# A change to a kernel

A Trainium2 kernel in raw Bass. Each change is traced through the code before it is run; then its result is given, and at the end why.

## The inputs

From the reference program:

~~~python
kernel_name = 'mk_decoder_postln_d2_seqx_r4_55b4b3'
~~~

The reference program's inputs, by name, type and shape:

~~~text
x: float32 [4, 512, 512]
ctx_512: float32 [4, 64, 128]
L0_attn_Wq: float32 [512, 512]
L0_attn_Wv: float32 [512, 512]
L0_attn_Wg: float32 [512, 512]
L0_attn_Wo: float32 [512, 512]
L0_attn_beta: float32 [16]
L0_attn_ln_g: float32 [512]
L0_attn_ln_b: float32 [512]
L0_xattn_Wq: float32 [512, 512]
L0_xattn_Wkv_expand: float32 [1024, 128]
L0_xattn_Wout: float32 [512, 512]
L0_ffn_W_up: float32 [2048, 512]
L0_ffn_W_gate: float32 [2048, 512]
L0_ffn_W_down: float32 [512, 2048]
L1_attn_w_q: float32 [512, 512]
L1_attn_w_kv: float32 [64, 512]
L1_attn_w_proj: float32 [512, 512]
L1_attn_b_proj: float32 [512]
L1_xattn_Wq: float32 [2048, 512]
L1_xattn_w_kc_q: float32 [16, 128, 384]
L1_xattn_w_kc_kv: float32 [16, 128, 128]
L1_xattn_W_qr: float32 [16, 384, 64]
L1_xattn_W_kr: float32 [16, 128, 64]
L1_xattn_Wo: float32 [512, 2048]
L1_ffn_router_gate: float32 [8, 512]
L1_ffn_expert_gate_up: float32 [8, 512, 512]
L1_ffn_expert_down: float32 [8, 256, 512]
~~~

## The kernel

This version passes the check below. Parts that the changes do not touch are left out, as marked.

~~~python
from contextlib import ExitStack, contextmanager
import numpy as np
import concourse.bass as bass
from concourse import mybir
F32, F16, BF16, U32 = mybir.dt.float32, mybir.dt.float16, mybir.dt.bfloat16, mybir.dt.uint32
ALU = mybir.AluOpType
ACT = mybir.ActivationFunctionType
AX = mybir.AxisListType
P = 128
B, S, D = 4, 512, 512
KC = D // P
ST = S // P
NT = B * ST
# ... lines 14 to 16 left out
FE = 2048
EPS = 1e-5
MAGIC = 1.5 * 2 ** 23
WS = 64.0
BQ_SCALE = HD ** -0.5 / WS
class Tally:
    def __init__(self, engine, sem):
        self.engine, self.sem, self.base, self.count = engine, sem, 0, 0
# ... lines 25 to 29 left out
    def link(self, ins):
        self.note(ins)
        self.settle()
    @contextmanager
    def loop(self, start, end, per):
        before = self.base + self.count
        with self.engine.Fori(start, end) as i:
            self.base, self.count = i * per + (before - start * per), 0
            yield i
            assert self.count == per, (self.count, per)
        self.base, self.count = before + (end - start) * per, 0
def build(nc, io):
# ... lines 42 to 46 left out
    def sem(name):
        return ctx.enter_context(nc.semaphore(name))
    with ctx:
        resid = at("resid", 0, [NT, D], F32)
# ... lines 51 to 57 left out
        cols = at("cols", 65.25, [16], F32)
# ... lines 59 to 66 left out
        tern_scale, tern_inv = tern[:, 0, :], tern[:, 1, :]
        banks = ctx.enter_context(nc.psum_tensor("banks", [P, 8, 512], F32))
# ... lines 69 to 74 left out
        tabs_in = sem("tabs_in")
        TABS_B, TABS_D, TABS_E, TABS_F = 16 * 2, 16 * 6, 16 * 10, 16 * 12
# ... lines 77 to 90 left out
        ln_lo = sem("ln_lo")
# ... lines 92 to 96 left out
        def vector_stats(vec, step, tile):
            vec.nop(nofuse=True)
            step.link(nc.vector.bn_stats(bn_raw[:, :], resid[:, tile, :]))
            vec.nop(nofuse=True)
            step.link(nc.vector.bn_aggr(bn_mv[:, :], bn_raw[:, :]))
            nc.vector.tensor_scalar(ln_stat[:, tile, :], bn_mv[:, :], 1.0, None, ALU.mult).then_inc(ln_stats, 1)
        def vector_norm(vec, step, u):
            vec.wait_ge(ln_devs, u + 1)
            step.link(nc.vector.reciprocal(ln_inv[:, :], ln_dev[:, :]))
            def pair(i):
                for j in range(2):
# ... lines 108 to 111 left out
                    nc.vector.tensor_scalar(xn[j][:, :], resid[:, tile, :], ln_stat[:, tile, 0:1],
                                            ln_inv[:, bass.ds(tile, 1)], ALU.subtract, ALU.mult).then_inc(ln_norm, 1)
                for j in range(2):
                    n, tile = 16 * u + 2 * i + j, 2 * i + j
                    vec.wait_ge(ln_hi, n + 1)
                    nc.vector.tensor_tensor(
                        xT_lo[:, :, bass.ts(tile, P)], banks[:, 6 + j, :].rearrange("p (c t) -> p c t", c=KC),
                        xT_hi[:, :, bass.ts(tile, P)], ALU.subtract).then_inc(ln_lo, 1)
            turns(lambda a, b: step.loop(a, b, 0), pair, u)
        def scalar_norm(act, u):
            act.wait_ge(ln_stats, NT * (u + 1))
# ... lines 123 to 130 left out
        def tensor_norm(pe, u):
            def pair(i):
                for j in range(2):
                    n = 16 * u + 2 * i + j
                    pe.wait_ge(ln_norm, n + 1)
                    if u or not isinstance(i, int):
                        pe.wait_ge(ln_lo, n - 1)
# ... lines 138 to 141 left out
        def pool_norm(pool, u, bias=None):
            def pair(i):
                for j in range(2):
                    pool.wait_ge(ln_norm, 16 * u + 2 * i + j + 1)
                    if bias is None:
                        nc.gpsimd.tensor_copy(resid[:, 2 * i + j, :], xn[j][:, :]).then_inc(ln_kept, 1)
                    else:
                        nc.gpsimd.tensor_tensor(resid[:, 2 * i + j, :], xn[j][:, :], bias, ALU.add).then_inc(ln_kept, 1)
# ... lines 150 to 183 left out
        def sync_start(sp):
            sp.dma_start(cols[:, :], io["cols"]).then_inc(cols_in, 16)
# ... lines 186 to 191 left out
            sp.dma_start(resid[:, :, :], io["x"].rearrange("(t p) d -> p t d", p=P)).then_inc(resid_in, 16)
# ... lines 193 to 266 left out
        def scalar_a(act):
# ... lines 268 to 272 left out
            def magnitudes(c, slot):
                act.wait_ge(raw_in[slot], 16 * (c // 2 + 3))
# ... lines 275 to 299 left out
        def vector_a(vec, step):
# ... lines 301 to 310 left out
            def centre(b):
                vec.wait_ge(a_mean, b + 1)
                for m in range(KC):
                    nc.vector.tensor_tensor(a_y[:, b % 2, m, :], a_y[:, b % 2, m, :], banks[:, 6, :],
                                            ALU.subtract).then_inc(a_cent, 1)
# ... lines 316 to 328 left out
            def added(b):
                for t in range(ST):
                    vec.wait_ge(a_out, ST * b + t + 1)
                    vector_added(b * ST + t, banks[:, 6 + t % 2, :])
# ... lines 333 to 357 left out
            nc.vector.reciprocal(tern_inv, tern_scale).then_inc(tern_ready, 1)
# ... lines 359 to 361 left out
        def pool_split(pool, step, n, width, hi, lo, done, scale=WS):
            slot = raw[n % 2][:, 0:width]
# ... lines 364 to 366 left out
            nc.gpsimd.tensor_tensor(lo, slot, hi, ALU.subtract).then_inc(done, 1)
# ... lines 368 to 428 left out
        def sync_b(sp):
            sp.wait_ge(a_zlo, KC * B)
            sp.dma_start(ctx_raw[:, :, :, :], io["ctx2"]).then_inc(tabs_in, 16)
            sp.dma_start(causal64[:, :], io["causal64"]).then_inc(tabs_in, 16)
        def pool_b(pool, step):
            pool.wait_ge(tabs_in, TABS_B)
# ... lines 435 to 438 left out
        def tensor_b(pe):
# ... lines 440 to 486 left out
            def batch(b):
                first = isinstance(b, int)
                pe.wait_ge(ln_lo, NT * 0 + ST * (b + 1))
                if not first:
                    pe.wait_ge(b_cent, ST * b)
                keys_values(b)
                if not first:
                    pe.wait_ge(b_olo, KC * b)
                queries(b)
                pe.wait_ge(b_kvlo, 6 * (b + 1))
                pe.wait_ge(b_qlo, KC * (b + 1))
                scores(b, 0)
                scores(b, 1)
                if not first:
                    out(b - 1)
                    pe.wait_ge(b_added, ST * b)
                turned(b, 0)
                pe.wait_ge(b_cent, ST * b + 1)
                scores(b, 2)
                turned(b, 1)
                pe.wait_ge(b_cent, ST * b + 2)
                scores(b, 3)
                turned(b, 2)
                turned(b, 3)
                values(b)
            pe.wait_ge(w_b, 6)
            pe.wait_ge(ln_lo, NT)
# ... lines 514 to 517 left out
        def scalar_b(act):
            def batch(b):
# ... lines 520 to 525 left out
                for a in range(2):
                    r = slice(64 * a, 64 * a + 64)
                    nc.scalar.mul(vbd_hi[r, :, a, :], banks[r, 5, :].rearrange("p (c a d) -> p c a d", a=2, d=HD)[:, :, a, :],
                                  1 / WS).then_inc(b_kvhi, 1)
                for m in range(KC):
                    act.wait_ge(b_q, KC * b + m + 1)
                    nc.scalar.mul(bq_hi[:, m, :], banks[:, m, :], BQ_SCALE).then_inc(b_qhi, 1)
# ... lines 533 to 535 left out
                def high(t):
                    act.wait_ge(b_pt, ST * b + t + 1)
                    nc.scalar.copy(pt_hi[:, :, bass.ts(t, P)], turn_banks(t)).then_inc(b_pthi, 1)
# ... lines 539 to 550 left out
                more = not isinstance(b, int)
# ... lines 552 to 575 left out
            batch(0)
            with act.Fori(1, B) as b:
                batch(b)
        def vector_b(vec, step):
            def added(b):
                for t in range(ST):
                    tile = b * ST + t
                    vec.wait_ge(b_out, tile + 1)
                    nc.vector.scalar_tensor_tensor(out=resid[:, tile, :], in0=banks[:, 2 + t % 2, :], scalar=1 / WS,
                                                   in1=resid[:, tile, :], op0=ALU.mult, op1=ALU.add)\
                        .then_inc(b_added, 1)
                    vec.wait_ge(b_added, tile + 1)
                    vector_stats(vec, step, tile)
            def batch(b):
                for i in range(4):
                    r = slice(HD * i, HD * i + HD)
                    vec.wait_ge(b_kvhi, 6 * (b + 1))
                    nc.vector.scalar_tensor_tensor(
                        out=kbd_lo[r, :, i, :], in0=banks[r, 4, 0:256].rearrange("p (m l) -> p m l", m=KC), scalar=1 / WS,
                        in1=kbd_hi[r, :, i, :], op0=ALU.mult, op1=ALU.subtract).then_inc(b_kvlo, 1)
                for a in range(2):
                    r = slice(64 * a, 64 * a + 64)
                    nc.vector.scalar_tensor_tensor(
                        out=vbd_lo[r, :, a, :], in0=banks[r, 5, :].rearrange("p (c a d) -> p c a d", a=2, d=HD)[:, :, a, :],
                        scalar=1 / WS, in1=vbd_hi[r, :, a, :], op0=ALU.mult, op1=ALU.subtract).then_inc(b_kvlo, 1)
                for m in range(KC):
                    vec.wait_ge(b_qhi, KC * b + m + 1)
                    nc.vector.scalar_tensor_tensor(out=bq_lo[:, m, :], in0=banks[:, m, :], scalar=BQ_SCALE,
                                                   in1=bq_hi[:, m, :], op0=ALU.mult, op1=ALU.subtract).then_inc(b_qlo, 1)
# ... lines 605 to 611 left out
                def low(t):
                    vec.wait_ge(b_pthi, ST * b + t + 1)
                    nc.vector.tensor_tensor(pt_lo[:, :, bass.ts(t, P)], turn_banks(t), pt_hi[:, :, bass.ts(t, P)],
                                            ALU.subtract).then_inc(b_ptlo, 1)
# ... lines 616 to 619 left out
                more = not isinstance(b, int)
                soft(0)
                soft(1)
                if more:
                    added(b - 1)
                low(0)
                soft(2)
                if more:
                    cut(0)
                    cut(1)
                low(1)
                soft(3)
                low(2)
                low(3)
                if more:
                    cut(2)
                    cut(3)
                for m in range(KC):
                    vec.wait_ge(b_ohi, KC * b + m + 1)
                    nc.vector.tensor_tensor(bo_lo[:, m, :], banks[:, m, :], bo_hi[:, m, :], ALU.subtract)\
# ... lines 640 to 644 left out
            vec.wait_ge(tabs_in, TABS_B)
            vec.wait_ge(ln_kept, NT)
            batch(0)
            with step.loop(1, B, 1 + 4 * 3 + 2 * ST) as b:
                batch(b)
            added(B - 1)
        EC = FE // P
# ... lines 652 to 662 left out
        c_added = sem("c_added")
        def tensor_c(pe):
            def up_gate(b, e, j):
                n = EC * b + e
                for w, used, done in ((0, c_act, c_up), (1, c_prod, c_gate)):
                    pe.wait_ge(used, n + 1)
                    out = banks[:, 2 * (j % 2) + w, :]
                    for k in range(KC):
                        nc.tensor.matmul(out, wc[:, KC * w + k, bass.ts(e, P)], xT_hi[:, k, bass.ts(b, S)],
                                         start=k == 0, stop=False)
                        last = nc.tensor.matmul(out, wc[:, KC * w + k, bass.ts(e, P)], xT_lo[:, k, bass.ts(b, S)],
                                                start=False, stop=k == KC - 1)
# ... lines 675 to 701 stand in the diff
                act.wait_ge(c_prod, n + 1)
                nc.scalar.activation(c_silu[:, j % 2, :], banks[:, 2 * (j % 2), :], ACT.Silu,
                                     scale=tern_scale[:, 0:1]).then_inc(c_act, 1)
            def high(n, j):
                act.wait_ge(c_prod, n + 3)
                act.wait_ge(c_down, n + 1)
                nc.scalar.copy(ch_hi[:, j % 2, :], c_hid[:, j % 2, :]).then_inc(c_hi, 1)
            act.sem_inc(c_act, 2)
# ... lines 710 to 718 stand in the diff
                vec.wait_ge(c_act, n + 3)
                nc.vector.scalar_tensor_tensor(out=c_hid[:, j % 2, :], in0=banks[:, 2 * (j % 2) + 1, :],
                                               scalar=tern_scale[:, 1:2], in1=c_silu[:, j % 2, :],
                                               op0=ALU.mult, op1=ALU.mult).then_inc(c_prod, 1)
            def low(n, j):
                vec.wait_ge(c_hi, n + 1)
                nc.vector.tensor_tensor(ch_lo[:, j % 2, :], c_hid[:, j % 2, :], ch_hi[:, j % 2, :], ALU.subtract)\
                    .then_inc(c_lo, 1)
# ... lines 727 to 748 stand in the diff
        wd_lo = at("wd_lo", 191, [2, KC, D], F16)
        wdk_hi = at("wdk_hi", 199, [KC, P], F16)
        wdk_lo = at("wdk_lo", 200, [KC, P], F16)
        wdv_hi = at("wdv_hi", 201, [KC, HD], F16)
# ... lines 753 to 800 left out
        BLOCKS = ((0, 0, 3, 0), (1, 1, 3, 0), (2, 0, 2, 0), (2, 0, 0, 384), (3, 1, 2, 0), (3, 1, 0, 384),
                  (4, 0, 1, 0), (4, 1, 1, 256))
        def prob_block(slot, a, j):
            bank, _, _, first = next(x for x in BLOCKS if x[1] == a and x[2] == ST - 1 - j)
            return d_prob[:, slot, bank, first:first + (ST - j) * P]
        def above(n, least):
            return not isinstance(n, int) or n >= least
# ... lines 808 to 811 left out
        def rotated_before(b, m):
            n = 5 * b + (3, 4, 6, 7)[m]
            return min(n, 5 * B) if isinstance(n, int) else n
        def sync_d(sp):
            sp.wait_ge(b_olo, KC * B)
            for dst, src in ((xpos[:, :, :], "xpos"), (bias_d[:, :], "bias_d"), (d_one[:, :], "d_one")):
                sp.dma_start(dst, io[src]).then_inc(tabs_in, 16)
            sp.wait_ge(b_out, NT)
            sp.dma_start(swap16[:, :], io["swap16"]).then_inc(tabs_in, 16)
# ... lines 821 to 826 left out
        def pool_weights_d(pool, step):
# ... lines 828 to 839 left out
            pool.wait_ge(tabs_in, TABS_D)
            for slot in range(2):
                nc.gpsimd.tensor_copy(d_ks[96:P, slot, :, :],
                                      d_one[96:P, :].unsqueeze(2).to_broadcast([HD, KV, S])).then_inc(w_d, 1)
                pool.wait_ge(w_d, 8 + slot)
        def pool_zero_d(pool):
            pool.wait_ge(d_proj, 1)
            pool.wait_ge(ln_kept, 3 * NT)
            nc.gpsimd.memset(d_qs[96:P, :, :], 0.0).then_inc(w_d, 1)
            pool.wait_ge(w_d, 10)
        def sync_stack(sp):
            with sp.Fori(0, B) as b:
# ... lines 852 to 860 left out
        def tensor_d(pe):
# ... lines 862 to 931 left out
            def unit(b, m):
                u, first, final = KC * b + m, isinstance(b, int) and b == 0, isinstance(b, int) and b == B - 1
# ... lines 934 to 965 left out
            pe.wait_ge(tabs_in, TABS_D)
            pe.wait_ge(ln_lo, 3 * NT)
# ... lines 968 to 986 left out
        def scalar_d(act):
            def copied(b, i):
# ... lines 989 to 992 left out
                nc.scalar.mul(d_raw[:, :], banks[:, 1, :], 1 / WS).then_inc(d_rawd, 1)
            def high(b, i):
                act.wait_ge(d_rotd, 5 * b + i + 1)
                if i >= 2:
                    act.wait_ge(d_stack[(i - 2) % 2], stacked(b, i - 2))
                elif above(b, 1):
                    act.wait_ge(d_stack[1], stacked(b - 1, KC - 1))
                nc.scalar.copy(dr_hi[:, :], d_rot[:, :]).then_inc(d_rhi, 1)
# ... lines 1001 to 1021 left out
            def unit(b, m):
                u, final = KC * b + m, isinstance(b, int) and b == B - 1
                coming, keys_too = not (final and m >= 2), m == 1 and not final
                cb, cm = next_unit(b, m, 2)
                row_of_maxima(u, m)
                if m == 2 and not final:
                    high(b + 1, 0)
                    keys(b + 1)
                if m == 0:
                    values(b)
                if coming:
                    copied(cb, cm + 1)
                for i in range(10):
                    exps(u, i)
                    if i == 2 and coming:
                        high(cb, cm + 1)
                    if i == 5 and keys_too:
                        copied(b + 1, 0)
                    if i == 6 and above(u, 1):
                        divided(*last_unit_of(b, m))
# ... lines 1042 to 1054 left out
        def vector_d(vec, step):
# ... lines 1056 to 1072 left out
            def low(b, i):
                vec.wait_ge(d_rhi, 5 * b + i + 1)
                if i == 0:
                    rows, shape = slice(2 * HD, 3 * HD), [HD, KV, S]
                    nc.vector.tensor_tensor(d_ks[rows, b % 2, :, :], d_rot[rows, :].unsqueeze(1).to_broadcast(shape),
                                            dr_hi[rows, :].unsqueeze(1).to_broadcast(shape), ALU.subtract).then_inc(d_klo, 1)
                else:
                    nc.vector.tensor_tensor(dr_lo[:, :], d_rot[:, :], dr_hi[:, :], ALU.subtract).then_inc(d_rlo, 1)
# ... lines 1081 to 1107 left out
            def added(b, t):
                tile = ST * b + t
                vec.wait_ge(d_out, tile + 1)
                nc.vector.scalar_tensor_tensor(out=resid[:, tile, :], in0=banks[:, 1, :], scalar=1 / WS,
                                               in1=resid[:, tile, :], op0=ALU.mult, op1=ALU.add).then_inc(d_added, 1)
                vec.wait_ge(d_added, 1 + tile + 1)
                vector_stats(vec, step, tile)
            def unit(b, m):
                u, final = KC * b + m, isinstance(b, int) and b == B - 1
# ... lines 1117 to 1146 left out
            vec.wait_ge(tabs_in, TABS_D)
            vec.wait_ge(ln_kept, 3 * NT)
# ... lines 1149 to 1171 left out
        W_Q, W_KCQ, W_QR, W_KR = 0, 1024, 2048, 2432
# ... lines 1173 to 1239 left out
        def sync_e(sp):
            sp.wait_ge(w_d, 4)
            sp.wait_ge(d_proj, 1)
            for dst, src in ((e_ctx[:, :, :, :], "e_ctx"), (e_ktab[:, :], "e_ktab"), (e_cos[:, :, :], "e_cos"),
                             (e_sin[:, :, :], "e_sin")):
                sp.dma_start(dst, io[src]).then_inc(tabs_in, 16)
# ... lines 1246 to 1251 left out
        def scalar_item(act, group, q):
            act.wait_ge(e_in[q % 2], 16 * (2 * group + q // 2 + 1))
            act.nop(nofuse=True)
            nc.scalar.mul(ew_hi[:, group % 2, q, :], e_raw[:, q % 2, :], WS).then_inc(e_whi, 1)
# ... lines 1256 to 1272 left out
        def tensor_e(pe):
# ... lines 1274 to 1279 left out
            def query(hp, b, a):
                for k in range(KC):
                    first = W_Q + k * 2 * P + a * P
# ... lines 1283 to 1285 left out
            def big(hp, b, a):
# ... lines 1287 to 1290 left out
                for c in range(4):
                    first = W_KCQ + a * 4 * P + c * P
# ... lines 1293 to 1295 left out
            def keys_side(hp, b):
                for c in range(QC):
                    first = W_QR + c * P
# ... lines 1299 to 1312 left out
            def turn(u):
# ... lines 1314 to 1325 left out
            def unit(hp, b):
                u = B * hp + b
                later = [not isinstance(u, int) or u >= n for n in range(4)]
                if b == 0:
                    pe.wait_ge(e_wlo, 4 * (hp + 1))
                    keys(hp)
                if later[1]:
                    pe.wait_ge(e_gd, u)
                query(hp, b, 0)
                if later[3]:
                    pe.wait_ge(e_ptlo, u - 2)
                query(hp, b, 1)
                if later[1]:
                    scores(u - 1)
                big(hp, b, 0)
                pe.wait_ge(e_krlo, 2 * (hp + 1))
                keys_side(hp, b)
                if later[2]:
                    pe.wait_ge(e_qlo, 2 * u + 2)
                    back(u - 2)
                big(hp, b, 1)
                if later[1]:
                    turn(u - 1)
            def product(h, j):
                pe.wait_ge(e_mlo, h + 1)
                hi, lo = ew_hi[:, (h // 4) % 2, j, :], ew_lo[:, (h // 4) % 2, j, :]
                mm3(pe, banks[:, j, :], hi[:, 0:P], lo[:, 0:P], hi[:, P:ITEM], lo[:, P:ITEM], True, True).then_inc(e_m, 1)
            pe.wait_ge(e_zeroed, 2)
            pe.wait_ge(e_kblo, 1)
            pe.wait_ge(ln_lo, 4 * NT)
            for b in range(B):
                unit(0, b)
            with pe.Fori(1, PAIRS) as hp:
                for b in range(B):
                    unit(hp, b)
# ... lines 1361 to 1364 left out
            turn(last_unit)
            pe.wait_ge(e_ptlo, last_unit)
            back(last_unit)
            for g in range(HEADS // 4):
                pe.wait_ge(e_wlo, 4 * (PAIRS + g + 1))
                for j in range(4):
                    product(4 * g + j, j)
            pe.wait_ge(e_mlo, 4 + HEADS)
            pe.wait_ge(e_ptlo, PAIRS * B)
            with pe.Fori(0, B) as b:
# ... lines 1375 to 1392 left out
        def scalar_e(act):
            def keys(hp):
                act.wait_ge(e_kr, hp + 1)
                act.nop()
                for a in range(2):
                    r = slice(64 * a, 64 * a + 64)
                    nc.scalar.mul(kr_hi[r, :, a, :], banks[r, 7, 0:B * LK].rearrange("p (b l) -> p b l", b=B), 1 / WS)\
                        .then_inc(e_krhi, 1)
            def query(u, a):
                act.wait_ge(e_q, 2 * u + a + 1)
                nc.scalar.mul(eq_hi[:, a, :], banks[:, 4 + a, :], 1 / WS).then_inc(e_qhi, 1)
# ... lines 1404 to 1409 left out
            def high(hp, b):
                act.wait_ge(e_back, B * hp + b + 1)
                act.nop(nofuse=True)
                nc.scalar.copy(ept_hi[:, hp, bass.ts(b, S)], banks[:, 5, :]).then_inc(e_pthi, 1)
            def unit(hp, b):
                u = B * hp + b
                later = [not isinstance(u, int) or u >= n for n in range(3)]
                if b == 0:
                    keys(hp)
                query(u, 0)
                query(u, 1)
                if later[1]:
                    scores(u - 1)
                act.wait_ge(e_gp, u + 1)
                nc.scalar.mul(e_g[:, :, :, :], banks[:, 4, 0:QC * P].rearrange("p (c a l) -> p c a l", a=2, l=LK),
                              1 / WS ** 2).then_inc(e_gd, 1)
                if later[2]:
                    high(*ago(hp, b, 2))
                scalar_item(act, hp + 1, b)
                if later[1]:
                    exps(u - 1)
            act.wait_ge(d_out, NT)
# ... lines 1432 to 1436 left out
            for b in range(B):
                unit(0, b)
            with act.Fori(1, PAIRS) as hp:
                for b in range(B):
                    unit(hp, b)
            last_unit = PAIRS * B - 1
            scores(last_unit)
            high(PAIRS - 1, B - 2)
            exps(last_unit)
            high(PAIRS - 1, B - 1)
            act.wait_ge(e_rot, 4 * PAIRS * B)
            for g in range(HEADS // 4):
# ... lines 1449 to 1453 left out
                for j in range(4):
                    h = 4 * g + j
                    act.wait_ge(e_m, h + 1)
                    nc.scalar.mul(em_hi[:, h, :], banks[:, j, :], 1 / WS).then_inc(e_mhi, 1)
            with act.Fori(0, B) as b:
                nc.scalar.copy(kb_hi[:, :], kvr_hi[:, b, :]).then_inc(e_kbhi, 1)
                act.wait_ge(e_out, 1 + ST * b)
# ... lines 1461 to 1466 stand in the diff
                    r = slice(64 * a, 64 * a + 64)
                    vec.wait_ge(e_krhi, 2 * hp + 2)
                    nc.vector.scalar_tensor_tensor(
                        out=kr_lo[r, :, a, :], in0=banks[r, 7, 0:B * LK].rearrange("p (b l) -> p b l", b=B),
                        scalar=1 / WS, in1=kr_hi[r, :, a, :], op0=ALU.mult, op1=ALU.subtract).then_inc(e_krlo, 1)
            def query(u, a):
                vec.wait_ge(e_qhi, 2 * u + a + 1)
                nc.vector.scalar_tensor_tensor(out=eq_lo[:, a, :], in0=banks[:, 4 + a, :], scalar=1 / WS,
                                               in1=eq_hi[:, a, :], op0=ALU.mult, op1=ALU.subtract).then_inc(e_qlo, 1)
            def rotate(u, a):
                n = 2 * u + a
                vec.wait_ge(e_big, n + 1)
                if not isinstance(u, int) or u:
                    vec.wait_ge(e_s, u)
                nc.vector.tensor_tensor(e_p[:, a, :, :], banks[:, 0:QC, :], e_cos[:, :, :], ALU.mult).then_inc(e_rot, 1)
                if not isinstance(n, int) or n:
                    vec.wait_ge(e_pd, QC * n)
                nc.vector.tensor_tensor(e_t2[:, :, :], banks[:, 1:QC + 1, :], e_sin[:, :, :], ALU.mult).then_inc(e_rot, 1)
            def low(hp, b):
                vec.wait_ge(e_pthi, B * hp + b + 1)
                nc.vector.tensor_tensor(ept_lo[:, hp, bass.ts(b, S)], banks[:, 5, :], ept_hi[:, hp, bass.ts(b, S)],
                                        ALU.subtract).then_inc(e_ptlo, 1)
            def soft(u):
# ... lines 1490 to 1495 left out
                if not isinstance(u, int) or u:
                    vec.wait_ge(e_back, u)
                nc.vector.tensor_tensor(probs, scores, top.unsqueeze(2).to_broadcast([P, groups, LK]), ALU.subtract)\
# ... lines 1499 to 1504 left out
            def unit(hp, b):
                u = B * hp + b
                later = [not isinstance(u, int) or u >= n for n in range(3)]
                if b == 0:
                    keys(hp)
                query(u, 0)
                query(u, 1)
                rotate(u, 0)
                if later[2]:
                    low(*ago(hp, b, 2))
                vector_item(vec, hp + 1, b)
                rotate(u, 1)
                if later[1]:
                    soft(u - 1)
            vec.wait_ge(tabs_in, TABS_E)
# ... lines 1520 to 1526 left out
            nc.vector.tensor_tensor(kvr_lo[:, :, :], kvr[:, :, :], kvr_hi[:, :, :], ALU.subtract).then_inc(e_kblo, 1)
            vec.wait_ge(e_zeroed, 2)
            vec.wait_ge(ln_kept, 4 * NT)
            for b in range(B):
                unit(0, b)
            with step.loop(1, PAIRS, 3 * B) as hp:
                for b in range(B):
                    unit(hp, b)
            last_unit = PAIRS * B - 1
            low(PAIRS - 1, B - 2)
            soft(last_unit)
            low(PAIRS - 1, B - 1)
            vec.sem_inc(e_mlo, 4)
            vec.sem_inc(e_added, ST)
            for g in range(HEADS // 4):
                if g + 1 < HEADS // 4:
                    for j in range(4):
                        vector_item(vec, PAIRS + g + 1, j)
                for j in range(4):
                    h = 4 * g + j
# ... lines 1547 to 1558 stand in the diff
                    nc.vector.scalar_tensor_tensor(out=resid[:, tile, :], in0=banks[:, 4 + t, :], scalar=1 / WS,
# ... lines 1560 to 1565 stand in the diff
        FW = GU + EM * D
        f_raw = at("f_raw", 71, [2, FW], F32)
        f_w = at("f_w", 162, [2, 2, FW], F16)
        f_rraw = at("f_rraw", 186, [KC, 32], F32)
        f_rhi = at("f_rhi", 186.5, [KC, 32], F16)
        f_rlo = at("f_rlo", 186.75, [KC, 32], F16)
        f_iota = at("f_iota", 65.75, [EXPERTS], F32)
# ... lines 1573 to 1575 left out
        fh_lo = at("fh_lo", 110, [2, EM, S], F16)
        f_prob = at("f_prob", 114, [NT, EXPERTS], F32)
        f_cand = at("f_cand", 114.5, [NT, EXPERTS], F32)
        f_one = at("f_one", 115, [2, NT, EXPERTS], F32)
        f_take = at("f_take", 116, [NT, EXPERTS], F32)
# ... lines 1581 to 1587 stand in the diff
        f_gate = sem("f_gate")
        f_up = sem("f_up")
        f_act = sem("f_act")
        f_prod = sem("f_prod")
        f_hi = sem("f_hi")
        f_lo = sem("f_lo")
        f_down = sem("f_down")
        f_added = sem("f_added")
        def sync_f(sp):
            sp.dma_start(f_iota[:, :], io["f_iota"]).then_inc(tabs_in, 16)
            sp.wait_ge(e_z, PAIRS * B)
            for j in range(2):
                sp.dma_start(f_raw[:, j, :], io["wf"][j]).then_inc(f_in[j], 16)
# ... lines 1601 to 1621 stand in the diff
                for half, done, used in ((0, f_gate, f_act), (1, f_up, f_prod)):
                    if not isinstance(n, int) or n >= EM:
                        pe.wait_ge(used, n - EM + 1)
                    for k in range(KC):
                        w = bass.ds(k * 2 * EI + half * EI + m * P, P)
                        last = mm3(pe, banks[:, 2 * m + half, :], f_w[:, e % 2, 0, w], f_w[:, e % 2, 1, w],
                                   xT_hi[:, k, bass.ts(b, S)], xT_lo[:, k, bass.ts(b, S)], k == 0, k == KC - 1)
                    last.then_inc(done, 1)
            def down(e, b):
                u = B * e + b
                pe.wait_ge(f_lo, EM * (u + 1))
                for t in range(ST):
                    if not isinstance(u, int) or u:
                        pe.wait_ge(f_added, NT + ST * (u - 1) + t + 1)
                    for m in range(EM):
                        w = bass.ds(GU + m * D, D)
                        last = mm3(pe, banks[:, 4 + t, :], fh_hi[:, b % 2, m, bass.ts(t, P)], fh_lo[:, b % 2, m, bass.ts(t, P)],
                                   f_w[:, e % 2, 0, w], f_w[:, e % 2, 1, w], m == 0, m == EM - 1)
# ... lines 1640 to 1651 stand in the diff
                    mm3(pe, banks[:, 4, bass.ts(tile, 32)], xT_hi[:, k, bass.ts(tile, P)], xT_lo[:, k, bass.ts(tile, P)],
                        f_rhi[:, k, :], f_rlo[:, k, :], k == 0, k == KC - 1)
            for k in range(KC):
                last = mm3(pe, banks[:, 4, bass.ts(NT - 1, 32)], xT_hi[:, k, bass.ts(NT - 1, P)],
                           xT_lo[:, k, bass.ts(NT - 1, P)], f_rhi[:, k, :], f_rlo[:, k, :], k == 0, k == KC - 1)
            last.then_inc(f_logit, 1)
            for b in range(B):
                if b == 1:
                    pe.wait_ge(f_lcent, 1)
                unit(0, b)
            with pe.Fori(1, EXPERTS) as e:
                for b in range(B):
                    unit(e, b)
            down(EXPERTS - 1, B - 1)
        def scalar_f(act):
            def unit(e, b):
                u = B * e + b
                for m in range(EM):
                    act.wait_ge(f_gate, EM * u + m + 1)
                    if not isinstance(u, int) or u:
                        act.wait_ge(f_prod, EM * (u - 1) + m + 1)
                    nc.scalar.activation(f_silu[:, m, :], banks[:, 2 * m, :], ACT.Silu, scale=1 / WS).then_inc(f_act, 1)
                    act.wait_ge(f_prod, EM * u + m + 1)
                    if not isinstance(u, int) or u >= 2:
                        act.wait_ge(f_down, ST * (u - 1))
# ... lines 1677 to 1687 stand in the diff
                return v.unsqueeze(2).to_broadcast(shape)
            def choose(i):
                top = f_top[:, i, :]
                step.link(nc.vector.tensor_reduce(top, f_prob[:, :, :], AX.X, ALU.max))
                step.link(nc.vector.tensor_tensor(f_cand[:, :, :], f_prob[:, :, :], over_e(top), ALU.is_equal))
                step.link(nc.vector.scalar_tensor_tensor(
                    out=f_cand[:, :, :], in0=f_cand[:, :, :], scalar=-float(EXPERTS),
# ... lines 1695 to 1697 left out
            def route():
                logits = banks[:, 4, :].rearrange("p (t e) -> p t e", e=32)[:, :, 0:EXPERTS]
                vec.wait_ge(f_logit, 1)
                step.link(nc.vector.tensor_reduce(f_col[:, :], logits, AX.X, ALU.max))
                nc.vector.tensor_tensor(f_prob[:, :, :], logits, over_e(f_col[:, :]), ALU.subtract).then_inc(vec_step, 1)
                step.count += 1
                step.settle()
                nc.vector.tensor_scalar(f_prob[:, :, :], f_prob[:, :, :], 1 / WS, None, ALU.mult).then_inc(f_lcent, 1)
# ... lines 1706 to 1719 left out
                step.link(nc.vector.tensor_scalar(f_take[:, :, :], f_take[:, :, :], 1 / WS ** 2, None, ALU.mult))
            def hidden(e, b):
                u = B * e + b
                for m in range(EM):
# ... lines 1724 to 1726 left out
                    if not isinstance(u, int) or u:
# ... lines 1728 to 1731 left out
                    nc.vector.tensor_tensor(fh_lo[:, b % 2, m, :], f_h[:, m, :], fh_hi[:, b % 2, m, :], ALU.subtract)\
                        .then_inc(f_lo, 1)
            def added(e, b):
                for t in range(ST):
                    n, tile = ST * (B * e + b) + t, b * ST + t
                    vec.wait_ge(f_down, n + 1)
                    vec.wait_ge(f_added, n + 1)
                    nc.vector.scalar_tensor_tensor(out=resid[:, tile, :], in0=banks[:, 4 + t, :],
                                                   scalar=f_take[:, tile, bass.ds(e, 1)], in1=resid[:, tile, :],
# ... lines 1741 to 1757 stand in the diff
                vector_stats(vec, step, tile)
            vec.wait_ge(ln_devs, 6)
            step.link(nc.vector.reciprocal(ln_inv[:, :], ln_dev[:, :]))
            with step.loop(0, NT, 0) as tile:
                nc.vector.tensor_scalar(resid[:, tile, :], resid[:, tile, :], ln_stat[:, tile, 0:1],
                                        ln_inv[:, bass.ds(tile, 1)], ALU.subtract, ALU.mult).then_inc(ln_norm, 1)
# ... lines 1764 to 1766 left out
        def _(sp):
# ... lines 1768 to 1776 left out
            with sp.Fori(1, 6) as i:
# ... lines 1778 to 1784 left out
            with sp.Fori(1, 6) as i:
# ... lines 1786 to 1793 left out
            for i in range(B):
                sp.wait_ge(ln_norm, NT * 5 + ST * (i + 1))
                sp.dma_start(out[:, ST * i:ST * i + ST, :], resid[:, ST * i:ST * i + ST, :]).then_inc(stored, 16)
            sp.wait_ge(stored, 16 * B)
        @block.gpsimd
        def _(pool):
# ... lines 1800 to 1807 left out
            pool_norm(pool, 1)
            pool_weights_d(pool, step)
            pool.wait_ge(tabs_in, TABS_D)
            pool_norm(pool, 2, bias_d[:, :])
# ... lines 1812 to 1823 stand in the diff
            scalar_a(act)
            scalar_norm(act, 0)
            scalar_b(act)
            scalar_norm(act, 1)
# ... lines 1828 to 1834 left out
            act.wait_ge(ln_stats, NT * 6)
# ... lines 1836 to 1866 left out
def layout(x, ctx_512, L0_attn_Wq, L0_attn_Wv, L0_attn_Wg, L0_attn_Wo, L0_attn_beta, L0_attn_ln_g, L0_attn_ln_b,
# ... lines 1868 to 1877 left out
    cols = np.zeros((P, 16), f)
    cols[:, 0] = EPS
    cols[:, 13], cols[:, 14] = MAGIC, -MAGIC
    cols[:, 1:5] = np.repeat(np.asarray(L0_attn_beta), HD).reshape(KC, P).T
    cols[:, 5:9] = np.asarray(L0_attn_ln_g).reshape(KC, P).T
    cols[:, 9:13] = np.asarray(L0_attn_ln_b).reshape(KC, P).T
# ... lines 1884 to 1957 left out
~~~

## The check

Each version is built for the chip and then run in the instruction-level simulator with its race detector on. The run must end, and the outputs must be finite and agree with the reference within bounds. A version can fail by a data race, a semaphore race, a deadlock, NaN or inf, wrong values, a read of memory that it has not written, or a refusal by the build. The simulator fills memory that was never written with NaN and refuses most reads of bytes that still belong to an earlier tile.

## Change 1, to the kernel above

~~~diff
--- before.py
+++ after.py
@@ -675,27 +675,34 @@
                     last.then_inc(done, 1)
             def down(b, q, j, first, final):
                 pe.wait_ge(c_lo, EC * b + 4 * q + j + 1)
+                if first:
+                    pe.wait_ge(c_added, ST * (b + 1))
                 for t in range(ST):
                     nc.tensor.matmul(banks[:, 4 + t, :], ch_hi[:, j % 2, bass.ts(t, P)], wc[:, 8 + q, bass.ts(j, D)],
                                      start=first, stop=False)
                     last = nc.tensor.matmul(banks[:, 4 + t, :], ch_lo[:, j % 2, bass.ts(t, P)], wc[:, 8 + q, bass.ts(j, D)],
                                             start=False, stop=final)
                 last.then_inc(c_down, 1)
-            def four(b, q, first, final):
+            def batch(b):
+                pe.wait_ge(ln_lo, NT + ST * (b + 1))
                 for j in range(4):
-                    up_gate(b, 4 * q + j, j)
-                    if j == 1 and first:
-                        pe.wait_ge(c_added, ST * (b + 1))
+                    up_gate(b, j, j)
                     if j:
-                        down(b, q, j - 1, first and j == 1, False)
-                down(b, q, 3, False, final)
+                        down(b, 0, j - 1, j == 1, False)
+                    elif not isinstance(b, int):
+                        down(b - 1, EC // 4 - 1, 3, False, True)
+                with pe.Fori(1, EC // 4) as q:
+                    for j in range(4):
+                        up_gate(b, 4 * q + j, j)
+                        if j:
+                            down(b, q, j - 1, False, False)
+                        else:
+                            down(b, q - 1, 3, False, False)
             pe.wait_ge(w_c, 12)
-            with pe.Fori(0, B) as b:
-                pe.wait_ge(ln_lo, NT + ST * (b + 1))
-                four(b, 0, True, False)
-                with pe.Fori(1, 3) as q:
-                    four(b, q, False, False)
-                four(b, 3, False, True)
+            batch(0)
+            with pe.Fori(1, B) as b:
+                batch(b)
+            down(B - 1, EC // 4 - 1, 3, False, True)
         def scalar_c(act):
             def silu(n, j):
                 act.wait_ge(c_up, n + 1)
@@ -710,9 +717,7 @@
             with act.Fori(0, B * EC // 4) as q:
                 for j in range(4):
                     silu(4 * q + j, j)
-                    if j:
-                        high(4 * q + j - 1, j - 1)
-                high(4 * q + 3, 3)
+                    high(4 * q + j, j)
         def vector_c(vec, step):
             def product(n, j):
                 vec.wait_ge(c_gate, n + 1)
@@ -727,22 +732,36 @@
             vec.wait_ge(ln_kept, 2 * NT)
             vec.sem_inc(c_prod, 2)
             vec.sem_inc(c_added, ST)
-            with step.loop(0, B, 2 * ST) as b:
-                with vec.Fori(0, EC // 4) as q:
-                    n = EC * b + 4 * q
-                    for j in range(4):
-                        product(n + j, j)
-                        if j:
-                            low(n + j - 1, j - 1)
-                    low(n + 3, 3)
+            def added(b):
                 vec.wait_ge(c_down, EC * (b + 1) + 2)
                 for t in range(ST):
-                    tile = b * ST + t
-                    nc.vector.scalar_tensor_tensor(out=resid[:, tile, :], in0=banks[:, 4 + t, :],
-                                                   scalar=tern_scale[:, 2:3], in1=resid[:, tile, :],
+                    nc.vector.scalar_tensor_tensor(out=resid[:, b * ST + t, :], in0=banks[:, 4 + t, :],
+                                                   scalar=tern_scale[:, 2:3], in1=resid[:, b * ST + t, :],
                                                    op0=ALU.mult, op1=ALU.add).then_inc(c_added, 1)
-                    vec.wait_ge(c_added, ST + tile + 1)
-                    vector_stats(vec, step, tile)
+            def stats(b, t):
+                vec.wait_ge(c_added, ST * (b + 1) + t + 1)
+                vector_stats(vec, step, b * ST + t)
+            def batch(b):
+                more = not isinstance(b, int)
+                for j in range(4):
+                    product(EC * b + j, j)
+                    low(EC * b + j, j)
+                    if more and j == 0:
+                        added(b - 1)
+                    if more and j:
+                        stats(b - 1, j - 1)
+                if more:
+                    stats(b - 1, ST - 1)
+                with vec.Fori(1, EC // 4) as q:
+                    for j in range(4):
+                        product(EC * b + 4 * q + j, j)
+                        low(EC * b + 4 * q + j, j)
+            batch(0)
+            with step.loop(1, B, 2 * ST) as b:
+                batch(b)
+            added(B - 1)
+            for t in range(ST):
+                stats(B - 1, t)
         KV = 5
         SHIFT = 64.0
         wd_hi = at("wd_hi", 183, [2, KC, D], F16)
@@ -1461,6 +1480,9 @@
                 for hp in range(PAIRS):
                     act.wait_ge(e_z, PAIRS * b + hp + 1)
                     nc.scalar.copy(ez_hi[:, hp, :], banks[:, hp, :]).then_inc(e_zhi, 1)
+            scalar_router(act)
+            for half in range(2):
+                scalar_half(act, 0, 0, 0, half)
         def vector_e(vec, step):
             def keys(hp):
                 for a in range(2):
@@ -1547,12 +1569,16 @@
                     vec.wait_ge(e_mhi, h + 1)
                     nc.vector.scalar_tensor_tensor(out=em_lo[:, h, :], in0=banks[:, j, :], scalar=1 / WS,
                                                    in1=em_hi[:, h, :], op0=ALU.mult, op1=ALU.subtract).then_inc(e_mlo, 1)
-            with step.loop(0, B, 2 * ST) as b:
+            def batch(b):
                 nc.vector.tensor_scalar(kb_lo[:, :], kvr_lo[:, b, :], 1.0, None, ALU.mult).then_inc(e_kblo, 1)
                 for hp in range(PAIRS):
                     vec.wait_ge(e_zhi, PAIRS * b + hp + 1)
                     nc.vector.tensor_tensor(ez_lo[:, hp, :], banks[:, hp, :], ez_hi[:, hp, :], ALU.subtract)\
                         .then_inc(e_zlo, 1)
+                if isinstance(b, int):
+                    vector_router(vec)
+                    for half in range(2):
+                        vector_half(vec, 0, 0, half)
                 for t in range(ST):
                     tile = b * ST + t
                     vec.wait_ge(e_out, 1 + tile + 1)
@@ -1560,6 +1586,9 @@
                                                    in1=resid[:, tile, :], op0=ALU.mult, op1=ALU.add).then_inc(e_added, 1)
                     vec.wait_ge(e_added, ST + tile + 1)
                     vector_stats(vec, step, tile)
+            with step.loop(0, B - 1, 2 * ST) as b:
+                batch(b)
+            batch(B - 1)
         EXPERTS, EI = 8, 256
         EM = EI // P
         GU = KC * 2 * EI
@@ -1581,7 +1610,8 @@
         f_top = at("f_top", 116.5, [2, NT], F32)
         f_col = at("f_col", 116.75, [NT], F32)
         f_in = [sem(f"f_in{i}") for i in range(2)]
-        w_f = sem("w_f")
+        f_whi = sem("f_whi")
+        f_wlo = sem("f_wlo")
         f_logit = sem("f_logit")
         f_lcent = sem("f_lcent")
         f_lexp = sem("f_lexp")
@@ -1601,21 +1631,26 @@
             sp.dma_start(f_rraw[:, :, :], io["f_router"]).then_inc(tabs_in, 16)
             with sp.Fori(1, EXPERTS // 2) as i:
                 for j in range(2):
-                    sp.wait_ge(w_f, 2 * i + j)
+                    sp.wait_ge(f_wlo, 1 + 2 * (2 * i + j - 1))
                     sp.dma_start(f_raw[:, j, :], io["wf"][2 * i + j, :, :]).then_inc(f_in[j], 16)
-        def pool_router(pool, step):
-            pool.wait_ge(tabs_in, TABS_F)
-            step.link(nc.gpsimd.tensor_scalar(f_rraw[:, :, :], f_rraw[:, :, :], WS, None, ALU.mult))
-            step.link(nc.gpsimd.tensor_copy(f_rhi[:, :, :], f_rraw[:, :, :]))
-            nc.gpsimd.tensor_tensor(f_rlo[:, :, :], f_rraw[:, :, :], f_rhi[:, :, :], ALU.subtract).then_inc(w_f, 1)
-        def pool_expert(pool, step, e):
-            j = e % 2 if isinstance(e, int) else None
-            if e >= 2:
-                pool.wait_ge(f_down, NT * (e - 1))
-            pool.wait_ge(f_in[j], 16 * (e // 2 + 1))
-            step.link(nc.gpsimd.tensor_scalar(f_raw[:, j, :], f_raw[:, j, :], WS, None, ALU.mult))
-            step.link(nc.gpsimd.tensor_copy(f_w[:, j, 0, :], f_raw[:, j, :]))
-            nc.gpsimd.tensor_tensor(f_w[:, j, 1, :], f_raw[:, j, :], f_w[:, j, 0, :], ALU.subtract).then_inc(w_f, 1)
+        def scalar_router(act):
+            act.wait_ge(tabs_in, TABS_F)
+            nc.scalar.mul(f_rhi[:, :, :], f_rraw[:, :, :], WS).then_inc(f_whi, 1)
+        def vector_router(vec):
+            vec.wait_ge(f_whi, 1)
+            nc.vector.scalar_tensor_tensor(out=f_rlo[:, :, :], in0=f_rraw[:, :, :], scalar=WS, in1=f_rhi[:, :, :],
+                                           op0=ALU.mult, op1=ALU.subtract).then_inc(f_wlo, 1)
+        def scalar_half(act, n, slot, turn, half):
+            cols = slice(half * FW // 2, (half + 1) * FW // 2)
+            act.wait_ge(f_in[slot], 16 * (turn + 1))
+            if above(n, 2):
+                act.wait_ge(f_down, NT * (n - 1))
+            nc.scalar.mul(f_w[:, slot, 0, cols], f_raw[:, slot, cols], WS).then_inc(f_whi, 1)
+        def vector_half(vec, n, slot, half):
+            cols = slice(half * FW // 2, (half + 1) * FW // 2)
+            vec.wait_ge(f_whi, 2 * n + half + 2)
+            nc.vector.scalar_tensor_tensor(out=f_w[:, slot, 1, cols], in0=f_raw[:, slot, cols], scalar=WS,
+                                           in1=f_w[:, slot, 0, cols], op0=ALU.mult, op1=ALU.subtract).then_inc(f_wlo, 1)
         def tensor_f(pe):
             def gate_up(e, b, m):
                 n = EM * (B * e + b) + m
@@ -1640,12 +1675,12 @@
                     last.then_inc(f_down, 1)
             def unit(e, b):
                 if b == 0:
-                    pe.wait_ge(w_f, e + 2)
+                    pe.wait_ge(f_wlo, 2 * e + 3)
                 for m in range(EM):
                     gate_up(e, b, m)
                 if b or not isinstance(e, int):
                     down(*ago(e, b, 1))
-            pe.wait_ge(w_f, 1)
+            pe.wait_ge(f_wlo, 1)
             pe.wait_ge(ln_lo, 5 * NT)
             with pe.Fori(0, NT - 1) as tile:
                 for k in range(KC):
@@ -1677,11 +1712,16 @@
                     nc.scalar.copy(fh_hi[:, b % 2, m, :], f_h[:, m, :]).then_inc(f_hi, 1)
             act.wait_ge(f_lcent, 1)
             nc.scalar.activation(f_prob[:, :, :], f_prob[:, :, :], ACT.Exp).then_inc(f_lexp, 1)
-            for b in range(B):
-                unit(0, b)
-            with act.Fori(1, EXPERTS) as e:
+            def expert(e, slot=None, turn=None):
                 for b in range(B):
                     unit(e, b)
+                    if slot is not None and b < 2:
+                        scalar_half(act, e + 1, slot, turn, b)
+            expert(0, 1, 0)
+            with act.Fori(0, EXPERTS // 2 - 1) as i:
+                for j in range(2):
+                    expert(2 * i + 1 + j, j, i + 1)
+            expert(EXPERTS - 1)
         def vector_f(vec, step):
             shape = [P, NT, EXPERTS]
             def over_e(v):
@@ -1741,17 +1781,22 @@
                                                    op0=ALU.mult, op1=ALU.add).then_inc(f_added, 1)
             def unit(e, b):
                 hidden(e, b)
-                if b or not isinstance(e, int):
+                if above(B * e + b, 1):
                     added(*ago(e, b, 1))
             vec.wait_ge(tabs_in, TABS_F)
             route()
             vec.sem_inc(f_added, NT)
             vec.wait_ge(ln_kept, 5 * NT)
-            for b in range(B):
-                unit(0, b)
-            with step.loop(1, EXPERTS, 0) as e:
+            def expert(e, slot=None):
                 for b in range(B):
                     unit(e, b)
+                    if slot is not None and b < 2:
+                        vector_half(vec, e + 1, slot, b)
+            expert(0, 1)
+            with step.loop(0, EXPERTS // 2 - 1, 0) as i:
+                for j in range(2):
+                    expert(2 * i + 1 + j, j)
+            expert(EXPERTS - 1)
             added(EXPERTS - 1, B - 1)
             vec.wait_ge(f_added, NT * (EXPERTS + 1))
             with step.loop(0, NT, 2) as tile:
@@ -1812,12 +1857,7 @@
             pool_zero_d(pool)
             pool_norm(pool, 3)
             pool_e(pool)
-            pool_router(pool, step)
-            for e in range(2):
-                pool_expert(pool, step, e)
             pool_norm(pool, 4)
-            for e in range(2, EXPERTS):
-                pool_expert(pool, step, e)
         @block.scalar
         def _(act):
             scalar_start(act)
~~~

### Trace

1. The hunks in order.
 - `tensor_c`: `down` takes the `c_added` wait. `four` becomes `batch`, which runs one chunk ahead over banks 0-3 (up/gate) and 4-7 (down).
 - `scalar_c`: `high(n)` follows `silu(n)` directly.
 - `vector_c`: `low(n)` follows `product(n)`. `added` and `stats` of batch b-1 move into batch b, with a tail for B-1.
 - `scalar_e` and `vector_e`: they gain router and expert-0 weight splitting. The last vector batch is peeled from the loop.
 - Semaphores: `w_f` becomes `f_whi` and `f_wlo`; `sync_f` and `tensor_f` waits are renumbered.
 - `scalar_f` and `vector_f`: experts run as 0, then pairs in a loop, then 7, with the next expert's halves split inside.
 - Pool: router and expert work is removed.

2. Phase C, PE order: up0, up1, d0, up2, d1, up3, d2, up4 (q=1), d3, and so on. For q≥1 and j=0, `down(b, q - 1, 3, False, False)` waits `c_lo` ≥ 16b+4q, which is the right chunk. For b=1, up16 precedes `down(0, 3, 3, False, True)`, waiting `c_lo` ≥ 16. Every chunk 0..15 of a batch occurs once; `start` is true only for chunk 0 and `stop` only for chunk 15. The tail call covers b=3.

3. Can `high` before the next `silu` deadlock? `high(n)` waits `c_prod` ≥ n+3, so with the seed of 2 it needs product(n), which needs `c_act` ≥ n+3, so silu(n). That was already issued. It also waits `c_down` ≥ n+1. The printed final wait `EC * (b + 1) + 2` implies a seed of 2, so this needs d(n-2). PE issues d(n-2) before up(n). Low(n) then needs only `c_hi` ≥ n+1. No cycle appears.

4. Reuse of buffers in phase C. up(n) waits `c_act`, `c_prod` ≥ n+1, hence silu(n-2) and product(n-2) have read the bank pair. product(n) overwrites `c_hid[n%2]` after low(n-2), which itself waited for high(n-2). `ch_lo` is rewritten by low(n) after high(n), which waited for d(n-2). `low` reading `c_hid` just after `product` on the same engine is ordered through `c_prod` and then `c_hi`, so it does not lean on the Vector pipe's queue order.

5. Are banks 4-7 restarted too early? d(16b) waits `c_added` ≥ 4(b+1). The seed is 4; b=1 needs 8, so all four adds of batch 0; b=3 needs 16. Vector runs `added(b-1)` after low(16b), waiting `c_down` ≥ 16b+2, that is d(16b-1). PE issues that after up(16b) and before its own `c_added` wait. The two do not wait on each other. For b=0 the seed still comes from `vec.sem_inc(c_added, ST)` after vector's `ln_kept` 2·NT wait, and PE meets the same two waits in the other order.

6. Stats. `stats(b, t)` waits 4(b+1)+t+1, equal to seed 4 plus the number of that add. Each batch with b≥1 makes four `vector_stats` calls with two links each, so count 8 equals `2 * ST`. batch(0) has none; the tail adds 8. Semaphore totals match the former loop, so later phases see the same counts.

7. `vector_e` peeled batch. Does vector's wait on `f_whi` ≥ 1 block ACT? ACT reaches `scalar_router` after its fourth trip, needing z(3) from PE and the `ez_hi` copies. The visible `e_out` wait there is 1+12, already satisfied by outputs of batches 0..2. Sync loads `f_raw` and `f_rraw` after `e_z` ≥ PAIRS·B, also PE's z(3). Vector has finished `added` of batch 2 and issued `ez_lo` before waiting. Nothing printed on that path needs `added` of batch 3. Loop count stays 8 per trip, and the peeled batch is outside.

8. Who owns the bytes of `f_w` (162-186 KiB: 2·2·3072·2 = 24 KiB) and `f_rhi`, `f_rlo` at that time? The removed Pool code was gated by `f_in[0]` or TABS_F, both after `e_z` ≥ PAIRS·B for the weights and router. ACT now waits for the same signals, and vector follows through `f_whi`. Pool previously also had its own order after `pool_e`; that body is left out. The visible rotation products in `vector_e` feed `e_pd` and PE scores ahead of z. The printed lines show no later owner.

9. Arithmetic of the split. Formerly raw·64 in place, then hi and the difference. Now ACT writes hi = fp16(64·raw) and vector computes 64·raw − hi. Multiplying by 64 is a power-of-two scaling, so values agree. ACT and VectorE operands are SBUF, same partitions, fp32 and fp16; the Trainium skill's VectorE page places the quadrant hazard only on inputs with different start quadrants, and these all start at 0. Halves are columns 0:1536 and 1536:3072. The local name `cols` shadows the tile only inside the helpers.

10. Counts. `f_whi`: router 1, expert n half h is number 2n+h+2, matching vector's wait. `f_wlo` ≥ 2e+3 at PE means router plus both halves of experts 0..e. Sync for expert 2 waits 3, for expert 3 waits 5, for expert 7 waits 13: the lo halves of expert n-2, each ordered after its hi read. So `f_raw` is not overwritten early, and each `f_in[j]` has one DMA in flight, which respects the skill's warning about shared DMA semaphores.

11. Slots. `expert(0, 1, 0)` prepares expert 1 in slot 1, turn 0. Loop i=0: e=1,2 prepare 2 (slot 0, turn 1) and 3 (slot 1, turn 1). i=2: e=5,6 prepare 6,7 with turn 3, waiting 64. Expert 7 prepares none.

12. Is `f_w` overwritten while PE reads it? Expert n waits `f_down` ≥ 16(n-1), all downs of n-2. PE completes matmuls in program order, so gate/up reads of n-2 are done too. Vector's lo write inherits this through `f_whi`. Does the wait close a cycle? During e, ACT after unit(e,0) needs down(e-1,3); PE issues it after gate_up(e,0), and it needs `f_added` for (e-1,2), already made by vector. Vector finishes added(e-1,3), then waits for ACT's half. No cycle. Expert e+1's DMA needs only expert e-1's halves.

13. Peeled `expert(7)` with integer e. `above(28, 1)` is true, so added(6,3) is not skipped; ACT's `u` tests take integers 28..31 correctly. `ago`'s body is left out. `step.loop(0, 3, 0)` contains no link, so its assertion holds.

14. Pool now goes from `pool_e` to `pool_norm(4)`, still gated by `ln_norm`; no remaining wait names `w_f` in the printed lines. One semaphore is added; the total cannot be formed.

15. No fault was found. The riskiest access is the early ACT/Vector write of `f_w` and its reuse, closed by `act.wait_ge(f_in[slot], 16 * (turn + 1))` and `act.wait_ge(f_down, NT * (n - 1))`. The forecast is a pass, with the unseen `pool_e` and omitted waits as residual risk.

Verdict before the run: it passes the check (chance of passing: 86 in 100).

### Result

The version passed the check.

## Why change 1 passed

A near version deadlocked:

~~~text
DeadlockException: Deadlock detected!
simulate(): machine quiescent with 5 timeline(s) still parked — deadlock:
  Core 0: PE waits for DVE, DVE waits for PE.
  The program has branches, so an instruction said to be still to come may never run.
  Core 0: PE is stuck at I-14829 (FusedRegOps, just before kernel.py:82): f_added (Sem251) is 124 and must be >= 125. DVE I-6718 (TensorScalarPtr, kernel.py:1779) would add 1, but comes 1 instruction after I-6717, where DVE is stuck; 15 more instructions would add to it.
[cut]
~~~

From that version to this one:

~~~diff
--- before.py
+++ after.py
@@ -1782,5 +1782,5 @@
             def unit(e, b):
                 hidden(e, b)
-                if b or not isinstance(e, int):
+                if above(B * e + b, 1):
                     added(*ago(e, b, 1))
             vec.wait_ge(tabs_in, TABS_F)
~~~

The riskiest place is the peeled `expert(EXPERTS - 1)` in `vector_f`, where `e` is a Python integer, 7. Formerly every expert after 0 came from a loop register, so `if b or not isinstance(e, int)` dropped only the call before the first unit.

Kept unchanged, that test is false at e=7, b=0 and skips `added(6, 3)`. The near version's message shows it. `f_added` holds the seed 16 plus four adds for each of u=0..26, so 16+108=124. PE's `down(7, 0)`, u=28, waits for `NT + ST * (u - 1) + t + 1`, which is 16+108+1=125.

DVE has gone on to `added(7, 0)`. Its wait `vec.wait_ge(f_down, n + 1)` likely needs 113, which only that PE `down` supplies. The message's one add plus 15 more are the 16 adds of expert 7; the four skipped ones are not in the program.

`above(B * e + b, 1)` keeps it right: 28 is at least 1, a register gives true, and only u=0 is skipped. PE still runs its experts 1..7 in a `Fori`, so its own older test holds. The deciding rule is from the code: each add PE waits for must be issued before the add that depends on that `down`.

On a chip. No chip run of this version is shown, and a pass in the simulator leaves that open.

The trace in hindsight. The forecast was right. Step 13 decided it: `above(28, 1)` is true, so `added(6, 3)` is issued at the peeled expert. It closed the skip without working out the stall that it prevents.



Recounted: `f_wlo` waits 3, 5 and 13, the last `f_in` wait 64, and the 24 KiB of `f_w` all hold.

Step 3 inferred the `c_down` seed from a printed wait; step 8 relied on the unseen `pool_e`, step 13 on the unseen `ago`, and step 14 could not total the semaphores. The pass settles these for the simulated run.

To carry over. When a loop's last trip is peeled, turning its index from a register into an integer, recheck every `isinstance` guard with that integer: one written to skip only the first trip may also skip the peeled one. Count the semaphore its skipped work would have raised.
